# A change to a kernel

A Trainium2 kernel in raw Bass. Each change is traced through the code before it is run; then its result is given, and at the end why.

## The inputs

From the reference program:

~~~python
kernel_name = 'mk_gnn_resnorm_d2_gnn_r64_e0b596'
~~~

The reference program's inputs, by name, type and shape:

~~~text
x: float32 [100000, 32]
src: int32 [25000]
dst: int32 [25000]
edge_attr_16: float32 [25000, 16]
L0_gnn_drone_feat: float32 [64, 16]
L0_gnn_node_W: float32 [64, 32]
L0_gnn_node_b: float32 [64]
L0_gnn_drone_W: float32 [64, 16]
L0_gnn_drone_b: float32 [64]
L0_gnn_convW0: float32 [256, 64]
L0_gnn_att_src0: float32 [4, 64]
L0_gnn_att_dst0: float32 [4, 64]
L0_gnn_convb0: float32 [64]
L0_gnn_ln_g0: float32 [64]
L0_gnn_ln_b0: float32 [64]
L0_gnn_convW1: float32 [256, 64]
L0_gnn_att_src1: float32 [4, 64]
L0_gnn_att_dst1: float32 [4, 64]
L0_gnn_convb1: float32 [64]
L0_gnn_ln_g1: float32 [64]
L0_gnn_ln_b1: float32 [64]
L0_gnn_out_W: float32 [32, 64]
L0_gnn_out_b: float32 [32]
L1_gnn_W_bond: float32 [16, 1024]
L1_gnn_b_bond: float32 [1024]
L1_gnn_W_ih: float32 [96, 32]
L1_gnn_W_hh: float32 [96, 32]
L1_gnn_b_ih: float32 [96]
L1_gnn_b_hh: float32 [96]
~~~

## The kernel

This version passes the check below. Parts that the changes do not touch are left out, as marked.

~~~python
import numpy as np
import concourse.bass as bass
from concourse import mybir
from contextlib import ExitStack
F32 = mybir.dt.float32
I32 = mybir.dt.int32
ALU = mybir.AluOpType
ACT = mybir.ActivationFunctionType
AX = mybir.AxisListType
P = 128
N_NODES, N_EDGES = 100000, 25000
XF, HF, HEADS, BONDF, STEPS = 32, 64, 4, 16, 4
T = -(-N_EDGES // P)
# ... lines 14 to 17 left out
BT = 28
EB = T // BT
QB = BT // 4
PAY = 2 + BONDF
SORT_T, HEAD = 256, 64
MID, LIFT, IDX_BITS = N_NODES // 2, 256, 15
FAR = float(np.finfo(np.float32).max)
EPS = 1e-5
BIG = 1e30
PARTS = [(0, 512), (512, 384)]
UNITS = [(0, 2), (2, 2), (4, 2), (6, 1)]
ALL = 16 * T
K_ID, K_C64, K_C32 = (i * P for i in range(3))
K_J2, K_J4 = 4 * P, 4 * P + 2
K_IOTA = 4 * P + 6
K_EDGE = K_IOTA + 512
K_JUNK = K_EDGE + T
K_END = K_JUNK + T
W_H0A, W_H0B = 0, P
W_XW = [2 * P, 2 * P + 512]
W_IH = W_XW[1] + 512
W_HH = W_IH + 3 * P
W_COL = W_HH + 3 * P
(C_NODEB, C_DRONEB, C_OUTB, C_BIHR, C_BIHZ, C_BIHN, C_BHHR, C_BHHZ, C_BHHN) = range(9)
C_CONVB, C_G, C_B = [9, 12], [10, 13], [11, 14]
N_COL = 15
W_END = W_COL + N_COL
# ... lines 45 to 49 left out
V_DF = V_DW + P
V_END = V_DF + 1
D_WC = [0, P]
D_OA, D_OB = 2 * P, 3 * P
D_RS, D_RD = [4 * P, 4 * P + 24], [4 * P + 48, 4 * P + 72]
D_C0 = 4 * P + 96
D_BC = [D_C0 + 1, D_C0 + 2]
# ... lines 57 to 63 stand in the diff
        def sem(name):
            return ctx.enter_context(nc.semaphore(name))
        def dram(name, shape, dt):
            return nc.dram_tensor(name, shape, dt, kind="Internal").ap()
        lists = dram("lists", (2, HEAD + P * SORT_T), F32)
# ... lines 69 to 74 left out
        ht_dram = [dram(f"ht_dram{l}", (EB, P, QB * 512), F32) for l in range(2)]
        h1d_dram = dram("h1d_dram", (EB, P, QB * 256), F32)
        xs_dram = dram("xs_dram", (P, T * XF), F32)
        xt_dram = dram("xt_dram", (EB, P, QB * 256), F32)
# ... lines 79 to 81 left out
        wt = sb("wt", W_END)
        dv = sb("dv", D_END)
        r1 = sb("r1", T * HF)
        r2 = sb("r2", T * HF)
        r3 = sb("r3", 2 * QB * 512)
        stage = sb("stage", 2 * BT * HF)
        l12 = sb("l12", 12 * T)
        alpha = sb("alpha", 2 * T * HEADS)
        nst = sb("nst", PAY * T)
        small = sb("small", 23 * T + 5 * P + 300)
        ps = ctx.enter_context(nc.psum_tensor("ps", [P, 8, 512], F32))
        def k(c, n=P):
            return kc[:, c:c + n]
        ident = k(K_ID)
        def col(c):
            return wt[:, W_COL + c:W_COL + c + 1]
        def dcol(c):
            return dv[:, c:c + 1]
# ... lines 100 to 113 left out
        def barrier(eng, who, clear=()):
            ends[who] += 1
            eng.drain().then_inc(phase_ended, 1)
            if who == "sp":
# ... lines 118 to 120 left out
                eng.sem_inc(phase_begins, 1)
            else:
                eng.wait_ge(phase_begins, ends[who])
        def phase_sems(phase, names):
            return [nc.alloc_semaphore(name=f"{phase}_{n}") for n in names.split()]
        def phase_over(sems):
            for s in sems:
                nc.release_semaphore(s)
        def loop(eng, n, body):
            with eng.Fori(0, n // 2) as i:
                body(2 * i, i, 0)
                body(2 * i + 1, i, 1)
            body(n - 1, n // 2, 0)
# ... lines 134 to 142 left out
        x_in, h1_in, agg_in = sem("x_in"), sem("h1_in"), sem("agg_in")
# ... lines 144 to 149 left out
        prep_pe, prep_dve = sem("prep_pe"), sem("prep_dve")
        sentinel_ready = sem("sentinel_ready")
        fl, fl_pe = sem("fl"), sem("fl_pe")
        tl_d, tl_p = sem("tl_d"), sem("tl_p")
        sx, sx_act = sem("sx"), sem("sx_act")
# ... lines 155 to 160 stand in the diff
            sp.dma_start(wt[:], weights).then_inc(ld, 16)
            sp.dma_start(pw, prep).then_inc(ld, 16)
            sp.dma_start(src_t, src.rearrange("(p t) -> p t", t=T)).then_inc(ld_keys, 16)
            sp.dma_start(dst_t, dst.rearrange("(p t) -> p t", t=T)).then_inc(ld_keys, 16)
            sp.dma_start(pay_s[:, :, 2:PAY], attr.rearrange("(p t) c -> p t c", t=T)).then_inc(ld_pay, 16)
# ... lines 166 to 170 left out
        def prep_dve_(dve):
# ... lines 172 to 175 left out
            v.memset(dcol(D_EPS), EPS)
            dve.wait_ge(ld, 48)
            dve.wait_ge(prep_pe, 1)
            v.tensor_tensor(dcol(D_C0), ps[:, 0, 0:1], col(C_NODEB), ALU.add).then_inc(prep_dve, 1)
            dve.wait_ge(prep_dve, 1)
            v.tensor_tensor(dcol(D_C0), dcol(D_C0), col(C_DRONEB), ALU.add)
            for l in range(2):
                v.tensor_single_scalar(dv[:, D_WC[l]:D_WC[l] + P], ps[:, 1 + l, 0:P], 1.0 / HEADS, ALU.mult)
                v.tensor_copy(dv[:, D_RS[l]:D_RS[l] + 24], ps[:, 1 + l, 128:152])
# ... lines 185 to 197 stand in the diff
            mm(ps[:, 0, 0:1], pw[:, V_DW:V_DW + P], pw[:, V_DF:V_DF + 1], start=True, stop=True)
            for l in range(2):
                wh = [pw[:, V_WH[l] + h * P:V_WH[l] + (h + 1) * P] for h in range(HEADS)]
                for h in range(HEADS):
                    mm(ps[:, 1 + l, 0:P], wh[h], k(K_C64), start=h == 0, stop=h == HEADS - 1)
# ... lines 203 to 206 left out
                    mm(ps[:, 1 + l, 152:176], wh[h], pw[:, V_AD1[l] + 24 * h:V_AD1[l] + 24 * h + 24],
                       start=h == 0, stop=False)
                    mm(ps[:, 1 + l, 152:176], wh[h], pw[:, V_AD2[l] + 24 * h:V_AD2[l] + 24 * h + 24],
                       start=False, stop=h == HEADS - 1)
# ... lines 211 to 217 stand in the diff
        W = 2 * SORT_T
        pair = [r3[:, 2 * T + i * W:2 * T + (i + 1) * W] for i in range(2)]
        turn_sign = r3[:, 2 * T + 2 * W:2 * T + 2 * W + 7 * P].rearrange("p (k c) -> p k c", k=7)
        lay_f, lay_i = (r3[:, 3072 + i * 512:3584 + i * 512] for i in range(2))
        lay_i = lay_i.bitcast(I32)
        lay_g, lay_h = (r3[:, 4096 + i * 512:4608 + i * 512].bitcast(I32) for i in range(2))
        odd = r3[:, 5120:5121]
# ... lines 225 to 231 left out
        def sort_start(dve):
# ... lines 233 to 238 left out
            dve.sem_inc(pay_ready, 1)
# ... lines 240 to 244 left out
            chain_dv(dve, v.tensor_single_scalar(keyf, keyf, float(MID), ALU.subtract))
# ... lines 246 to 265 left out
        def sort_dve(dve):
# ... lines 267 to 277 left out
            def turn(sign):
                dve.sem_inc(s_turn, 1)
# ... lines 280 to 300 left out
            dve.sem_inc(lists_sorted, 1)
            dve.sem_inc(s_turn, 1)
# ... lines 303 to 335 left out
        dense_sems = phase_sems("dn", "in0 in1 sh0 sh1 sx0 sx1 tr xt hm h0 z2 s2 v2 l2 r2 f2 a2 h1 z3 s3 t1 t1e v3 l3 r3 f3 a3 "
# ... lines 337 to 340 left out
        phase_over(dense_sems)
        off = [0]
# ... lines 343 to 355 left out
        h2b, sq2, sq3, rs2, rs3 = wides[6:11]
# ... lines 357 to 362 left out
        def blk(ap, b):
            return ap[bass.ds(b, 1)].rearrange("o p f -> (o p) f")
# ... lines 365 to 368 left out
        class At:
# ... lines 370 to 375 left out
            def half(self, d):
# ... lines 377 to 394 left out
        def dense_sp(sp):
            def load(at_, d):
                sp.dma_start(xr[at_.ring(d, 2)], blk(x_blk, at_.block(d))).then_inc(n_in[at_.ring(d, 2)], 16)
            def body(at_):
                if at_.has(3):
                    after(sp, n_tr, at_, 1)
                    load(at_, 3)
                if at_.has(-2):
                    after(sp, n_t1e, at_, -2)
                    sp.dma_start(blk(h1_blk, at_.block(-2)), h1o[at_.ring(-2, 2)]).then_inc(n_sh[at_.ring(-2, 2)], 16)
                if at_.has(-4):
                    after(sp, n_t5e, at_, -4)
                    sp.dma_start(blk(x1_blk, at_.block(-4)), x1o[at_.ring(-4, 2)]).then_inc(n_sx[at_.ring(-4, 2)], 16)
            load(At(0, 0), 0)
            load(At(0, 0), 1)
# ... lines 410 to 413 left out
        def dense_pe(pe):
            mm, tr = nc.tensor.matmul, nc.tensor.transpose
            def body(at_):
                def split(first, weight, data, done):
                    for h in range(2):
                        m = mm(ps[:, first + h, :], weight[h] if isinstance(weight, tuple) else weight,
                               data[:, h * 512:(h + 1) * 512] if data.shape[1] > 512 else data, start=True, stop=True)
                    m.then_inc(done, 1)
                if at_.has(-1):
                    after(pe, n_h0, at_, -1)
                    after(pe, n_f2, at_, -2)
                    split(0, dv[:, D_WC[0]:D_WC[0] + P], hb[at_.ring(-1, 2)], n_z2)
                if at_.has(0):
                    after(pe, n_xt, at_, 0)
                    after(pe, n_t5e, at_, -4)
                    split(6, (wt[:, W_H0A:W_H0A + P], wt[:, W_H0B:W_H0B + P]), xt_b[at_.ring(0, 4)], n_hm)
                if at_.has(-1):
                    after(pe, n_s2, at_, -1)
                    after(pe, n_l3, at_, -3)
                    split(4, dv[:, D_J64:D_J64 + P], sq2, n_v2)
                if at_.has(-2):
                    after(pe, n_h1, at_, -2)
                    after(pe, n_f3, at_, -3)
                    split(2, dv[:, D_WC[1]:D_WC[1] + P], h1b[at_.ring(-2, 2)], n_z3)
                if at_.has(-3):
                    after(pe, n_h2, at_, -3)
                    after(pe, n_h0, at_, 0)
                    mm(ps[:, 6, :], k(K_C32), xt_b[at_.ring(-3, 4)], start=True, stop=False)
                    mm(ps[:, 6, :], dv[:, D_OA:D_OA + P], h2b[:, 0:512], start=False, stop=False)
                    mm(ps[:, 6, :], dv[:, D_OB:D_OB + P], h2b[:, 512:1024], start=False, stop=True).then_inc(n_x1, 1)
                if at_.has(-2):
                    after(pe, n_l2, at_, -1)
                    for j in range(8):
                        t = tr(ps[:, 4 + j // 4, j % 4 * P:(j % 4 + 1) * P],
                               h1b[at_.ring(-2, 2)][:, j * P:(j + 1) * P], ident)
                    t.then_inc(n_t1, 1)
                if at_.has(-3):
                    after(pe, n_s4, at_, -3)
                    mm(ps[:, 7, :], dv[:, D_J32:D_J32 + P], sq4, start=True, stop=True).then_inc(n_v4, 1)
                if at_.has(-2):
                    after(pe, n_s3, at_, -2)
                    after(pe, n_t1e, at_, -2)
                    split(4, dv[:, D_J64:D_J64 + P], sq3, n_v3)
                if at_.has(1):
                    pe.wait_ge(n_in[at_.ring(1, 2)], 16 * at_.half(1) + 16)
                    after(pe, n_h0, at_, 0)
                    after(pe, n_l4, at_, -3)
                    for j in range(4):
                        t = tr(ps[:, 7, j * P:(j + 1) * P], xr[at_.ring(1, 2)][:, j * P:(j + 1) * P], ident)
                    t.then_inc(n_tr, 1)
                if at_.has(-3):
                    after(pe, n_f4, at_, -3)
                    for j in range(4):
                        t = tr(ps[:, 6, j * P:(j + 1) * P], rs4[:, j * P:(j + 1) * P], ident)
                    t.then_inc(n_t5, 1)
            dense_rounds(pe, body)
        def dense_act(act):
            a = nc.scalar.activation
            def body(at_):
                def log(out_, in_, ready, at_d, done):
                    after(act, ready, at_, at_d)
                    a(out_, in_, ACT.Ln, bias=dcol(D_EPS)).then_inc(done, 1)
# ... lines 476 to 478 left out
                if at_.has(-1):
                    after(act, n_z2, at_, -1)
                    a(wide(sq2), two(0), ACT.Square, bias=dcol(D_BC[0])).then_inc(n_s2, 1)
                if at_.has(0):
                    after(act, n_hm, at_, 0)
                    after(act, n_h1, at_, -2)
                    a(wide(hb[at_.ring(0, 2)]), two(6), ACT.Identity, bias=dcol(D_C0)).then_inc(n_h0, 1)
                if at_.has(-1):
                    after(act, n_h1, at_, -2)
                    log(wide(rs2), two(4), n_v2, -1, n_l2)
                    power(rs2, n_l2, -1, n_r2)
                if at_.has(-2):
                    after(act, n_z3, at_, -2)
                    a(wide(sq3), two(2), ACT.Square, bias=dcol(D_BC[1])).then_inc(n_s3, 1)
                if at_.has(-3):
                    after(act, n_x1, at_, -3)
                    a(sq4, ps[:, 6, :], ACT.Square, bias=dcol(D_OBC)).then_inc(n_s4, 1)
# ... lines 496 to 501 left out
                if at_.has(1):
                    after(act, n_tr, at_, 1)
                    a(xt_b[at_.ring(1, 4)], ps[:, 7, :], ACT.Identity).then_inc(n_xt, 1)
# ... lines 505 to 508 left out
        def dense_dve(dve):
            v = nc.vector
            def scaled(at_, d, z, bias, rs, rooted, done):
                after(dve, rooted, at_, d)
                v.scalar_tensor_tensor(out=rs, in0=z, scalar=bias, in1=rs, op0=ALU.add, op1=ALU.mult).then_inc(done, 1)
            def shifted(at_, d, l, tn, scaled_, done):
                after(dve, scaled_, at_, d)
                v.tensor_scalar(tn, tn, col(C_G[l]), col(C_B[l]), ALU.mult, ALU.add).then_inc(done, 1)
# ... lines 517 to 519 left out
            def body(at_):
                if at_.has(-4):
                    after(dve, n_t5, at_, -4)
                    if at_.has(-6):
                        dve.wait_ge(n_sx[at_.ring(-4, 2)], 16 * at_.half(-4))
# ... lines 525 to 533 left out
                if at_.has(-2):
                    after(dve, n_t1, at_, -2)
                    if at_.has(-4):
                        dve.wait_ge(n_sh[at_.ring(-2, 2)], 16 * at_.half(-2))
# ... lines 538 to 623 left out
        def carry_pe(pe, kk, reverse=False):
# ... lines 625 to 627 left out
            tr(ps[0:kk, 6, 0:P], end_c[:, 0:kk], ident).then_inc(tl_p, 1)
            ntl["pe_d"] += 1
            pe.wait_ge(tl_d, ntl["pe_d"])
            tr(ps[:, 7, 0:kk], lanes[0:kk, (1 if reverse else 0):(1 if reverse else 0) + P],
               ident[0:kk, 0:kk]).then_inc(tl_p, 1)
            ntl["pe_d"] += 1
        y64 = r1[:].rearrange("p (f t) -> p f t", t=T)
        rows64 = r2[:].rearrange("p (t f) -> p t f", f=HF)
        xg = r1[:].rearrange("p (d t f) -> p d t f", d=2, f=XF)
        SB = BT * XF
        x1rows = r2[:, 0:T * XF].rearrange("p (t f) -> p t f", f=XF)
        stg = [stage[:, s * BT * HF:(s + 1) * BT * HF] for s in range(2)]
        ht = [r3[:, s * QB * 512:(s + 1) * QB * 512].rearrange("p (q h d c) -> p q h d c", q=QB, h=2, d=2)
              for s in range(2)]
        ht_flat = [r3[:, s * QB * 512:(s + 1) * QB * 512] for s in range(2)]
# ... lines 643 to 648 stand in the diff
            s_tr, s_xt, s_hm, s_ht, s_lg, s_l12, s_free, s_st, s_off = sems[4:]
            phase_over(sems)
            ahead_ht = 2 * l
            def sp_(sp):
                def load(b, slot):
                    if l == 0:
                        sp.dma_start(stg[slot].rearrange("p (d c) -> p d c", d=2),
                                     r1[:].rearrange("p (d c) -> p d c", d=2)[:, :, bass.ds(b * SB, SB)])\
                            .then_inc(s_in[slot], 16)
                    else:
                        sp.dma_start(stg[slot], r2[:, bass.ds(b * (BT * HF), BT * HF)])\
                            .then_inc(s_in[slot], 16)
                        sp.dma_start(ht[slot][:, :, :, 1, :],
                                     blk(h1d_dram, b).rearrange("p (q h c) -> p q h c", q=QB, h=2)
                                     ).then_inc(s_inh[slot], 16)
                def body(b, half, slot, ahead=True):
                    if ahead:
                        sp.wait_ge(s_l12, b + 1)
                        sp.sem_inc(s_off, 1)
                        sp.wait_ge((x_in, h1_in)[l], b + 2)
                        load(b + 1, 1 - slot)
                    sp.wait_ge(s_ht, QB * b + QB + ahead_ht)
                    sp.dma_start(blk(ht_dram[l], b), ht_flat[slot]).then_inc(s_st, 16)
                    if l == 0:
                        sp.dma_start(blk(xt_dram, b), xtb[slot]).then_inc(s_st, 16)
                    sp.wait_ge(s_st, (32 - 16 * l) * b + (32 - 16 * l))
                    sp.sem_inc(s_free, 1)
                sp.wait_ge((x_in, h1_in)[l], 1)
                sp.sem_inc(s_free, 2)
                load(0, 0)
                with sp.Fori(0, EB // 2) as i:
# ... lines 680 to 682 left out
            def pe_(pe):
                mm, tr = nc.tensor.matmul, nc.tensor.transpose
                def body(b, half, slot):
                    pe.wait_ge(s_in[slot], 16 * half + 16)
                    if l == 1:
                        pe.wait_ge(s_inh[slot], 16 * half + 16)
                    def logits(q):
                        pe.wait_ge(s_ht, QB * b + q + 1 + ahead_ht)
# ... lines 691 to 695 left out
                        m.then_inc(s_lg, 1)
                    for q in range(QB):
                        pe.wait_ge((s_xt, s_ht)[l], QB * b + q + 1)
                        if l == 0:
                            tr(ps[:, q % 2, 0:P], stg[slot][:, q * P:(q + 1) * P], ident)
                            tr(ps[:, q % 2, P:2 * P], stg[slot][:, SB + q * P:SB + (q + 1) * P],
                               ident).then_inc(s_tr, 1)
                            pe.wait_ge(s_xt, QB * b + q + 3)
                            rhs = xtb[slot][:, q * 256:(q + 1) * 256]
                            mm(ps[:, 2 + q % 2, 0:256], wt[:, W_H0A:W_H0A + P], rhs, start=True, stop=True)
                            mm(ps[:, 2 + q % 2, 256:512], wt[:, W_H0B:W_H0B + P], rhs,
                               start=True, stop=True).then_inc(s_hm, 1)
                        else:
                            tr(ps[:, q % 2, 0:P], stg[slot][:, (2 * q) * P:(2 * q + 1) * P], ident)
                            tr(ps[:, q % 2, P:2 * P], stg[slot][:, (2 * q + 1) * P:(2 * q + 2) * P],
                               ident).then_inc(s_tr, 1)
# ... lines 712 to 715 left out
            def act_(act):
                a = nc.scalar.activation
                def body(b, half, slot):
                    act.wait_ge(s_free, b + 1)
                    for q in range(QB):
                        act.wait_ge(s_tr, QB * b + q + 1)
                        if l == 0:
                            a(xtb[slot][:, q * 256:(q + 1) * 256], ps[:, q % 2, 0:256],
                              ACT.Identity).then_inc(s_xt, 1)
                            act.wait_ge(s_hm, QB * b + q + 1)
                            a(ht[slot][:, q].rearrange("p h d c -> p (h d c)"), ps[:, 2 + q % 2, :],
                              ACT.Identity, bias=dcol(D_C0)).then_inc(s_ht, 1)
                        else:
                            a(ht[slot][:, q, :, 0, :], ps[:, q % 2, 0:256].rearrange("p (h c) -> p h c", h=2),
                              ACT.Identity).then_inc(s_ht, 1)
                    act.wait_ge(s_lg, QB * b + QB)
                    a(l12v[:, :, bass.ds(b * BT, BT)],
                      ps[:, 4 + slot, 0:12 * BT].rearrange("p (t j) -> p j t", j=12),
                      ACT.Identity).then_inc(s_l12, 1)
                act.sem_inc((s_xt, s_ht)[l], 2)
                act.sem_inc(s_l12, 1)
                loop(act, EB, body)
            return sp_, pe_, act_, sems
        nsx = [0]
        nar = [r2[:, i * HEADS * T:(i + 1) * HEADS * T].rearrange("p (h t) -> p h t", h=HEADS) for i in range(7)]
        def softmax_dve(dve, l):
# ... lines 742 to 782 left out
            dve.sem_inc(sx_act, 1)
# ... lines 784 to 821 left out
        def gat_values(l):
            sems = phase_sems(f"v{l}", "in0 in1 mm pr fd y")
            s_in = sems[0:2]
            s_mm, s_pr, s_fd, s_y = sems[2:]
            phase_over(sems)
            PB = 2 * QB
            def sp_(sp):
                def load(b, slot):
                    sp.dma_start(ht_flat[slot], blk(ht_dram[l], b)).then_inc(s_in[slot], 16)
                def body(b, half, slot):
                    sp.wait_ge(s_y, PB * b + 1)
                    load(b + 1, 1 - slot)
                load(0, 0)
                with sp.Fori(0, EB // 2) as i:
                    body(2 * i, i, 0)
                    body(2 * i + 1, i, 1)
            def pe_(pe):
                mm = nc.tensor.matmul
                def body(b, half, slot):
                    pe.wait_ge(s_in[slot], 16 * half + 16)
                    for j in range(PB):
                        pe.wait_ge(s_pr, PB * b + j + 1)
                        for d in range(2):
                            m = mm(ps[:, 2 * (j % 2) + d, :], ht[slot][:, j // 2, j % 2, d, :],
                                   wt[:, W_XW[l]:W_XW[l] + 512], start=True, stop=True)
                        m.then_inc(s_mm, 1)
                loop(pe, EB, body)
            def dve_(dve):
# ... lines 850 to 858 left out
                def body(b, half, slot):
                    for j in range(PB):
                        g = j % 2
                        dve.wait_ge(s_mm, PB * b + j + 1)
                        v.tensor_tensor(
                            prod[g].rearrange("p (d u f) -> p d u f", d=2, u=2 * HEADS),
                            ps[:, 2 * g:2 * g + 2, :].rearrange("p d (u f) -> p d u f", u=2 * HEADS),
                            alv[:, :, bass.ds(b * BT + 2 * j, 2), :].rearrange("p d t h -> p d (t h)")
                            .unsqueeze(3).broadcast_to([P, 2, 2 * HEADS, HF]),
                            ALU.mult).then_inc(s_pr, 1)
                        if j:
                            finish(b, j - 1)
                    finish(b, PB - 1)
                dve.sem_inc(s_pr, 2)
                loop(dve, EB, body)
            return sp_, pe_, dve_, sems
        nscn = [0]
        steps = nst[:, 0:16 * T]
        def tile_flags(dve, flag):
            nc.vector.tensor_copy(steps.rearrange("p (i t) -> p i t", t=T),
                                  flag.unsqueeze(1).broadcast_to([P, 16, T])).then_inc(sc, 1)
# ... lines 880 to 893 left out
        def gat_post(l):
            sems = phase_sems(f"p{l}", "in0 in1 sel tmp row tr st z zc sq v sd rs rt re r tn rl hn to oe free dma")
            s_in = sems[0:2]
# ... lines 897 to 906 left out
            def sp_(sp):
                def load(b, slot):
                    if l == 0:
                        sp.dma_start(res[slot].rearrange("p (q h c) -> p q h c", q=QB, h=2),
                                     blk(ht_dram[0], b).rearrange("p (q h d c) -> p q h d c", q=QB, h=2, d=2)
                                     [:, :, :, 1, :]).then_inc(s_in[slot], 16)
                    else:
                        sp.dma_start(res[slot], blk(h1d_dram, b)).then_inc(s_in[slot], 16)
                        sp.dma_start(xin[slot].rearrange("p (q c) -> p q c", q=QB),
                                     blk(xt_dram, b).rearrange("p (q d c) -> p q d c", q=QB, d=2)
                                     [:, :, 1, :]).then_inc(s_in[slot], 16)
                def body(b, half, slot, ahead=True):
                    if ahead:
                        sp.wait_ge(s_oe, NU * b + 2)
                        load(b + 1, 1 - slot)
                    if l == 0:
                        sp.wait_ge(s_hn, NU * b + NU)
                        sp.dma_start(blk(h1d_dram, b), hout[slot]).then_inc(s_dma, 16)
                        sp.wait_ge(s_dma, 16 * b + 16)
                        sp.sem_inc(s_free, 1)
                if l == 0:
                    sp.sem_inc(s_free, 2)
                for part, c in zip(psel, (0, 1024)):
                    sp.dma_start(part, sel[0:8, c:c + part.shape[1]]).then_inc(s_sel, 16)
                load(0, 0)
                with sp.Fori(0, EB // 2) as i:
                    body(2 * i, i, 0)
                    body(2 * i + 1, i, 1)
                body(EB - 1, EB // 2, 0, ahead=False)
            def pe_(pe):
# ... lines 937 to 996 left out
            def act_(act):
                a = nc.scalar.activation
                def body(b, half, slot):
                    for i, couple in couples:
                        w = NU * b + i
                        def stats(kk):
                            for g, q0, nq in couple:
                                act.wait_ge(s_v, per * w + 2 * kk + g + 1)
                                a(prs[g][:, 0:4 * nq], ps[:, 4 + g, 0:4 * nq], ACT.Sqrt,
                                  bias=dcol(D_EPS)).then_inc(s_sd, 1)
# ... lines 1007 to 1013 left out
                        for g, q0, nq in couple:
                            act.wait_ge(s_z, per * w + g + 1)
                            a(psq[g][:, 0:nq * 256], ps[:, 2 + g, 0:nq * 256], ACT.Square,
                              bias=dcol(D_BC[l])).then_inc(s_sq, 1)
                            a(pzc[g][:, 0:nq * 256], ps[:, 2 + g, 0:nq * 256], ACT.Identity,
                              bias=dcol(D_BC[l])).then_inc(s_zc, 1)
# ... lines 1020 to 1024 left out
                        if l == 1:
                            for g, q0, nq in couple:
                                m = nq * P
                                act.wait_ge(s_z, 2 * w + 2 + g + 1)
                                a(psq[g][:, 0:m], ps[:, 6 + g, 0:m], ACT.Square,
                                  bias=dcol(D_OBC)).then_inc(s_sq, 1)
                                a(pzc[g][:, 0:m], ps[:, 6 + g, 0:m], ACT.Identity,
                                  bias=dcol(D_OBC)).then_inc(s_zc, 1)
                            stats(1)
                loop(act, EB, body)
            def dve_(dve):
# ... lines 1036 to 1083 left out
        off[0] = 0
# ... lines 1085 to 1112 left out
        def dgru_sp(sp):
            def load(t, s):
                sp.dma_start(gxr[s], blk(x1_blk, 3 * t + s)).then_inc(gi[s], 16)
# ... lines 1116 to 1335 left out
        def init_sp(sp):
            def load(b, slot):
                sp.dma_start(stg[slot].rearrange("p (d c) -> p d c", d=2),
                             r1[:].rearrange("p (d c) -> p d c", d=2)[:, :, bass.ds(b * SB, SB)])\
                    .then_inc(mi[slot], 16)
# ... lines 1341 to 1350 left out
            def body(b, half, slot):
                pe.wait_ge(mi[slot], 16 * half + 16)
                pe.wait_ge(mi_cp, 2 * b + 1)
                for d in range(2):
                    for q in range(QB):
                        t = tr(ps[:, 2 * d + q // 4, (q % 4) * P:(q % 4 + 1) * P],
                               stg[slot][:, d * SB + q * P:d * SB + (q + 1) * P], ident)
                t.then_inc(mi_tr, 1)
# ... lines 1359 to 1361 left out
            def body(b, half, slot):
                act.wait_ge(mi_tr, b + 1)
                for o, d in ((hs, 0), (hd, 1)):
                    for p, (c, n) in enumerate(PARTS):
                        last_ = a(o[:, bass.ds(b * SB + c, n)], ps[:, 2 * d + p, 0:n], ACT.Identity)
                last_.then_inc(mi_cp, 2)
# ... lines 1368 to 1370 left out
        mg_mm, mg_v, mg_pr, mg_rd, mg_y = (sem(f"mg_{n}") for n in ("mm", "v", "pr", "rd", "y"))
# ... lines 1372 to 1376 left out
        def msg_sp(sp):
            def load(b, slot):
                sp.dma_start(hq[slot], hd[:, bass.ds(b * SB, SB)]).then_inc(mg[slot], 16)
# ... lines 1380 to 1416 left out
            def body(b, half, slot):
                pe.wait_ge(mg[slot], 16 * half + 16)
                for q in range(QB):
                    msg_pe_group(pe, 0, b, hq[slot], q)
            loop(pe, EB, body)
        def msg_dve(dve):
            def body(b, half, slot):
                for q in range(QB):
                    msg_dve_group(dve, 0, b, q)
# ... lines 1426 to 1445 left out
            def body(b, half, slot):
                dve.wait_ge(r_free, EB * m + b + 1)
                form_rows(dve, b, slot, r_tmp, r_row, EB * m)
# ... lines 1449 to 1453 left out
            def body(b, half, slot):
                sp.wait_ge(r_row, EB * m + b + 1)
                sp.dma_start(agg_tab[0:EP, :].rearrange("(p t) f -> p (t f)", t=T)
                             [:, bass.ds(b * SB, SB)], ering[slot]).then_inc(r_st, 16)
                sp.wait_ge(r_st, 16 * EB * m + 16 * b + 16)
                sp.sem_inc(r_free, 1)
# ... lines 1460 to 1485 left out
        def srcgru_act(act, m):
            s = es
            a = nc.scalar.activation
            def body(b, half, slot):
                for p, (c, n) in enumerate(PARTS):
                    w = 2 * EB * m + 2 * b + p
                    act.wait_ge(s["tr"], w + 1)
                    a(e_at[p], ps[:, 4 * p + 3, 0:n], ACT.Identity).then_inc(s["at"], 1)
                for p, (c, n) in enumerate(PARTS):
                    w = 2 * EB * m + 2 * b + p
                    act.wait_ge(s["mm"], 4 * w + 1)
                    a(e_r[p], ps[:, 4 * p, 0:n], ACT.Sigmoid, bias=dcol(D_BR)).then_inc(s["rz"], 1)
                    act.wait_ge(s["mm"], 4 * w + 2)
                    a(e_z[p], ps[:, 4 * p + 1, 0:n], ACT.Sigmoid, bias=dcol(D_BZ)).then_inc(s["rz"], 1)
                for p, (c, n) in enumerate(PARTS):
                    act.wait_ge(s["u"], 2 * EB * m + 2 * b + p + 1)
                    a(e_n[p], e_u[p], ACT.Tanh, bias=col(C_BIHN)).then_inc(s["n"], 1)
# ... lines 1503 to 1512 left out
        def new_state(dve, s, w, p, old, new, dc):
            v = nc.vector
            dve.wait_ge(s["n"], w + 1)
            v.tensor_tensor(e_d[p], old, e_n[p], ALU.subtract).then_inc(s["dc"], 1)
# ... lines 1517 to 1521 left out
        def srcgru_dve(dve, m):
            def body(b, half, slot):
                form_rows(dve, b, slot, es["tmp"], es["row"], EB * m)
                for p in range(2):
                    new_input(dve, es, 2 * EB * m + 2 * b + p, p, 4 * p + 2, 4 * p + 3,
                              6 * EB * m + 6 * b + p + 1)
                for p, (c, n) in enumerate(PARTS):
                    h = hs[:, bass.ds(b * SB + c, n)]
                    new_state(dve, es, 2 * EB * m + 2 * b + p, p, h, h, 6 * EB * m + 6 * b + 2 * p + 3)
            if m == 0:
                dve.sem_inc(es["h"], 2)
            loop(dve, EB, body)
        ed = {n: sem(f"d_{n}") for n in ("in0", "in1", "tr", "at", "mm", "rz", "u", "n", "dc", "h", "st", "free")}
        fring = [stage[:, (2 + s) * SB:(3 + s) * SB] for s in range(2)]
        def dst_sp(sp, m):
            s = ed
            def load(b, slot):
                sp.wait_ge(agg_in, EB * m + b + 1)
                sp.dma_start(fring[slot], ag[:, bass.ds(b * SB, SB)]).then_inc(s[f"in{slot}"], 16)
            def body(b, slot, ahead=True):
                sp.wait_ge(s["h"], 2 * EB * m + 2 * b + 4)
                sp.dma_start(hd[:, bass.ds(b * SB, SB)], hq[slot]).then_inc(s["st"], 16)
                sp.wait_ge(s["st"], 16 * EB * m + 16 * b + 16)
                sp.sem_inc(s["free"], 1)
                if ahead:
                    load(b + 2, slot)
# ... lines 1548 to 1556 left out
            def body(b, half, slot):
                before = gru(b, half, slot)
                for q in range(QB):
                    if before[q]:
                        before[q]()
                    msg(b - 1, 1 - slot, q)
# ... lines 1563 to 1570 left out
        def dst_pe(pe, m):
            s = ed
            mm, tr = nc.tensor.matmul, nc.tensor.transpose
            def gru(b, half, slot):
                def parts(p):
# ... lines 1576 to 1578 left out
                    def turn():
                        if p == 0:
                            pe.wait_ge(s[f"in{slot}"], 16 * (4 - slot) * m + 16 * half + 16)
# ... lines 1582 to 1601 left out
        def dst_act(act, m):
            s = ed
            a = nc.scalar.activation
            def body(b, half, slot):
                for p, (c, n) in enumerate(PARTS):
                    w = 2 * EB * m + 2 * b + p
                    act.wait_ge(s["tr"], w + 1)
                    a(e_at[p], ps[:, 0, 0:n], ACT.Identity).then_inc(s["at"], 1)
                    act.wait_ge(s["mm"], 4 * w + 1)
                    a(e_r[p], ps[:, 0, 0:n], ACT.Sigmoid, bias=dcol(D_BR)).then_inc(s["rz"], 1)
                    act.wait_ge(s["mm"], 4 * w + 2)
                    a(e_z[p], ps[:, 1, 0:n], ACT.Sigmoid, bias=dcol(D_BZ)).then_inc(s["rz"], 1)
                    act.wait_ge(s["u"], w + 2)
                    a(e_n[p], e_u[p], ACT.Tanh, bias=col(C_BIHN)).then_inc(s["n"], 1)
            loop(act, EB, body)
        def dst_dve(dve, m):
            s = ed
            def gru(b, half, slot):
                def parts(p):
# ... lines 1621 to 1624 left out
                    def second():
                        if p == 0:
                            dve.wait_ge(s["free"], EB * m + b + 1)
# ... lines 1628 to 1630 left out
            if m == 0:
                dve.sem_inc(s["u"], 1)
                dve.sem_inc(s["h"], 2)
                dve.sem_inc(s["free"], 2)
# ... lines 1635 to 1648 left out
        def final_pe(pe):
            mm, tr = nc.tensor.matmul, nc.tensor.transpose
            def body(b, half, slot):
                for p, (c, n) in enumerate(PARTS):
                    w = 2 * b + p
                    pe.wait_ge(fs["y"], w + 1)
                    mm(ps[:, 4 * p, 0:n], k(K_C32), e_u[p], start=True, stop=True).then_inc(fs["c"], 1)
# ... lines 1656 to 1662 left out
                for p, (c, n) in enumerate(PARTS):
                    pe.wait_ge(fs["rs"], 2 * b + p + 1)
                    tr(ps[0:n // XF, 4 * p + 1, P:2 * P], f_rs[p], ident).then_inc(fs["rt"], 1)
# ... lines 1666 to 1679 left out
        def final_act(act):
            a = nc.scalar.activation
            def body(b, half, slot):
                for p, (c, n) in enumerate(PARTS):
                    act.wait_ge(fs["c"], 2 * b + p + 1)
                    a(e_z[p], ps[:, 4 * p, 0:n], ACT.Square).then_inc(fs["sq"], 1)
                    a(e_r[p], ps[:, 4 * p, 0:n], ACT.Identity).then_inc(fs["zc"], 1)
                for p, (c, n) in enumerate(PARTS):
                    act.wait_ge(fs["v"], 2 * b + p + 1)
                    a(f_rs[p], ps[:, 4 * p + 1, 0:n // XF], ACT.Sqrt, bias=dcol(D_EPS)).then_inc(fs["sd"], 1)
                for p, (c, n) in enumerate(PARTS):
                    act.wait_ge(fs["rt"], 2 * b + p + 1)
                    a(f_rt[p], ps[0:n // XF, 4 * p + 1, P:2 * P], ACT.Identity).then_inc(fs["re"], 1)
            loop(act, EB, body)
        def final_dve(dve):
            v = nc.vector
            def body(b, half, slot):
                for p, (c, n) in enumerate(PARTS):
                    v.tensor_tensor(e_u[p], x1s[:, bass.ds(b * SB + c, n)], hs[:, bass.ds(b * SB + c, n)],
                                    ALU.add).then_inc(fs["y"], 1)
                for p, (c, n) in enumerate(PARTS):
# ... lines 1701 to 1703 left out
                for p, (c, n) in enumerate(PARTS):
# ... lines 1705 to 1708 left out
                for p, (c, n) in enumerate(PARTS):
                    dve.wait_ge(fs["to"], 2 * b + p + 1)
                    v.tensor_copy(fin_rows[:, bass.ds(b * SB + c, n)], ps[:, 4 * p + 2, 0:n])\
                        .then_inc(fs["oe"], 1)
                dve.wait_ge(fs["oe"], 2 * b + 2)
# ... lines 1714 to 1720 stand in the diff
        @block.sync
        def _(sp):
            prep_sp(sp)
            barrier(sp, "sp")
# ... lines 1725 to 1728 left out
            sp.sem_inc(dense_done, 1)
            barrier(sp, "sp", dense_sems)
            for log, val, post in ((log0, val0, post0), (log1, val1, post1)):
                log[0](sp)
                barrier(sp, "sp", log[-1])
# ... lines 1734 to 1738 left out
            barrier(sp, "sp", gru_sems)
# ... lines 1740 to 1787 left out
        def _(act):
# ... lines 1789 to 1791 left out
            for l, (log, val, post) in enumerate(((log0, val0, post0), (log1, val1, post1))):
                log[2](act)
# ... lines 1794 to 1811 left out
        def _(dve):
            prep_dve_(dve)
            barrier(dve, "dve")
            sort_dve(dve)
            dense_dve(dve)
# ... lines 1817 to 1822 stand in the diff
                if l == 0:
                    flags_dve(dve, 1)
                tile_flags(dve, ns_f)
                barrier(dve, "dve")
                scan_y(dve, HF)
# ... lines 1828 to 1849 left out
        def _(pool):
            def scatter(table, index, rows, done):
                for t in range(T):
                    nc.gpsimd.indirect_dma_start(table, bass.IndirectOffsetOnAxis(ap=index(t), axis=0),
                                                 rows(t), None).then_inc(done, 16)
            def gather(rows, table, index, done):
                for t in range(T):
                    nc.gpsimd.indirect_dma_start(rows(t), None, table,
                                                 bass.IndirectOffsetOnAxis(ap=index(t), axis=0)).then_inc(done, 16)
            def scatter_blocks(table, index, rows, done, before):
                for t in range(T):
                    if t % BT == 0:
                        pool.wait_ge(rows_ready, before + t // BT + 1)
# ... lines 1863 to 1865 left out
            def gather_blocks(parts, arrived):
                for t in range(T + 1):
                    if t == T or (t > BT and t % BT == 4):
                        b = (t - 1) // BT if t == T else t // BT - 1
                        pool.wait_ge((got_even, got_odd)[b % 2], counts[b % 2])
                        pool.sem_inc(arrived, 1)
                    if t == T:
                        break
                    for rows, table, index in parts:
                        nc.gpsimd.indirect_dma_start(
                            rows(t), None, table, bass.IndirectOffsetOnAxis(ap=index(t), axis=0)
                        ).then_inc((got_even, got_odd)[t // BT % 2], 16)
# ... lines 1878 to 1984 left out
~~~

## The check

Each version is built for the chip and then run in the instruction-level simulator with its race detector on. The run must end, and the outputs must be finite and agree with the reference within bounds. A version can fail by a data race, a semaphore race, a deadlock, NaN or inf, wrong values, a read of memory that it has not written, or a refusal by the build. The simulator fills memory that was never written with NaN and refuses most reads of bytes that still belong to an earlier tile.

## Change 1, to the kernel above

~~~diff
--- before.py
+++ after.py
@@ -57,7 +57,9 @@
 D_OBC, D_EPS, D_BR, D_BZ, D_NBZ = D_C0 + 3, D_C0 + 4, D_C0 + 5, D_C0 + 6, D_C0 + 7
 D_J64 = D_C0 + 8
 D_J32 = D_J64 + P
-D_END = D_J32 + P
+D_XL = [D_J32 + P, D_J32 + P + 48]
+D_LC = D_J32 + P + 96
+D_END = D_LC + 24
 def build(nc, x, src, dst, attr, consts, weights, prep, bondw, sel, out):
     ctx = ExitStack()
     with ctx:
@@ -155,6 +157,7 @@
         sc = sem("sc")
         pw = r1[:, 0:V_END]
         fill = alpha[:, 0:128]
+        h0t = r3[:, 2 * T:2 * T + 2 * P]
         pos_fill = alpha[:, 128:128 + NP // P].bitcast(I32)
         def prep_sp(sp):
             sp.dma_start(kc[:], consts).then_inc(ld, 16)
@@ -185,13 +188,16 @@
                 v.tensor_copy(dv[:, D_RD[l]:D_RD[l] + 24], ps[:, 1 + l, 152:176])
                 v.tensor_copy(dcol(D_BC[l]), ps[:, 1 + l, 176:177])
             v.tensor_copy(dv[:, D_OA:D_OA + 2 * P], ps[:, 3, 0:2 * P])
+            v.tensor_copy(h0t, ps[:, 4, 0:2 * P])
             v.tensor_tensor(dv[:, D_J64:D_J64 + P], ident, k(K_C64), ALU.subtract)
             v.tensor_tensor(dv[:, D_J32:D_J32 + P], ident, k(K_C32), ALU.subtract)
             v.tensor_copy(dcol(D_OBC), ps[:, 3, 256:257])
             v.tensor_tensor(dcol(D_BR), col(C_BIHR), col(C_BHHR), ALU.add)
             v.tensor_tensor(dcol(D_BZ), col(C_BIHZ), col(C_BHHZ), ALU.add).then_inc(prep_dve, 1)
             dve.wait_ge(prep_dve, 2)
-            v.tensor_single_scalar(dcol(D_NBZ), dcol(D_BZ), -1.0, ALU.mult)
+            v.tensor_single_scalar(dcol(D_NBZ), dcol(D_BZ), -1.0, ALU.mult).then_inc(prep_dve, 1)
+            dve.wait_ge(prep_pe, 2)
+            v.tensor_copy(dv[:, D_XL[0]:D_XL[0] + 120], ps[:, 5, 0:120])
         def prep_pe_(pe):
             mm = nc.tensor.matmul
             pe.wait_ge(ld, 48)
@@ -211,7 +217,19 @@
                 mm(ps[:, 1 + l, 176:177], k(K_C64), col(C_CONVB[l]), start=True, stop=True)
             mm(ps[:, 3, 0:P], pw[:, V_OA:V_OA + P], k(K_C32), start=True, stop=True)
             mm(ps[:, 3, P:2 * P], pw[:, V_OB:V_OB + P], k(K_C32), start=True, stop=True)
-            mm(ps[:, 3, 256:257], k(K_C32), col(C_OUTB), start=True, stop=True).then_inc(prep_pe, 1)
+            mm(ps[:, 3, 256:257], k(K_C32), col(C_OUTB), start=True, stop=True)
+            for h in range(2):
+                w = nc.tensor.transpose(ps[:, 4, h * P:(h + 1) * P],
+                                        wt[:, (W_H0A, W_H0B)[h]:(W_H0A, W_H0B)[h] + P], ident)
+            w.then_inc(prep_pe, 1)
+            pe.wait_ge(prep_dve, 3)
+            for d, r in ((0, D_RS[0]), (1, D_RD[0])):
+                for h in range(2):
+                    mm(ps[:, 5, 48 * d + 24 * h:48 * d + 24 * h + 24], h0t[:, h * P:(h + 1) * P], dv[:, r:r + 24],
+                       start=True, stop=True)
+            c0 = dcol(D_C0).broadcast_to([P, P])
+            mm(ps[:, 5, 96:120], c0, dv[:, D_RS[0]:D_RS[0] + 24], start=True, stop=False)
+            mm(ps[:, 5, 96:120], c0, dv[:, D_RD[0]:D_RD[0] + 24], start=False, stop=True).then_inc(prep_pe, 1)
         src_t, dst_t = r3[:, 0:T].bitcast(I32), r3[:, T:2 * T].bitcast(I32)
         pay_s = nst[:].rearrange("p (t c) -> p t c", c=PAY)
         pay_si = nst[:].bitcast(I32).rearrange("p (t c) -> p t c", c=PAY)
@@ -643,6 +661,88 @@
         xtb = [r2[:, s * QB * 256:(s + 1) * QB * 256] for s in range(2)]
         l12v = l12[:].rearrange("p (j t) -> p j t", j=12)
         alv = alpha[:].rearrange("p (d t h) -> p d t h", d=2, h=HEADS)
+        def gat_logits0():
+            sems = phase_sems("g0", "in0 in1 tr xt hm ht lg l12 free st off")
+            s_in = sems[0:2]
+            s_tr, s_xt, s_hm, s_ht, s_lg, s_l12, s_free, s_st, s_off = sems[2:]
+            phase_over(sems)
+            COUPLES = [(0, 2), (2, 2), (4, 2), (6, 1)]
+            NC = len(COUPLES)
+            def sp_(sp):
+                def load(b, slot):
+                    sp.dma_start(stg[slot].rearrange("p (d c) -> p d c", d=2),
+                                 r1[:].rearrange("p (d c) -> p d c", d=2)[:, :, bass.ds(b * SB, SB)])\
+                        .then_inc(s_in[slot], 16)
+                def body(b, half, slot, ahead=True):
+                    if ahead:
+                        sp.wait_ge(s_tr, NC * b + 1)
+                        sp.sem_inc(s_off, 1)
+                        sp.wait_ge(x_in, b + 2)
+                        load(b + 1, 1 - slot)
+                    sp.wait_ge(s_ht, NC * b + NC)
+                    sp.dma_start(blk(ht_dram[0], b), ht_flat[slot]).then_inc(s_st, 16)
+                    sp.dma_start(blk(xt_dram, b), xtb[slot]).then_inc(s_st, 16)
+                    sp.wait_ge(s_st, 32 * b + 32)
+                    sp.sem_inc(s_free, 1)
+                sp.wait_ge(x_in, 1)
+                sp.sem_inc(s_free, 2)
+                load(0, 0)
+                with sp.Fori(0, EB // 2) as i:
+                    body(2 * i, i, 0)
+                    body(2 * i + 1, i, 1)
+                body(EB - 1, EB // 2, 0, ahead=False)
+            def pe_(pe):
+                mm, tr = nc.tensor.matmul, nc.tensor.transpose
+                def body(b, half, slot):
+                    pe.wait_ge(s_in[slot], 16 * half + 16)
+                    for c, (q0, nq) in enumerate(COUPLES):
+                        w, g = NC * b + c, c % 2
+                        pe.wait_ge(s_xt, w + 1)
+                        for q in range(nq):
+                            for d in range(2):
+                                t = tr(ps[:, g, (2 * q + d) * P:(2 * q + d + 1) * P],
+                                       stg[slot][:, d * SB + (q0 + q) * P:d * SB + (q0 + q + 1) * P], ident)
+                        t.then_inc(s_tr, 1)
+                        pe.wait_ge(s_xt, w + 3)
+                        pe.wait_ge(s_ht, w + 1)
+                        rhs = xtb[slot][:, q0 * 256:(q0 + nq) * 256]
+                        for h in range(2):
+                            m = mm(ps[:, 2 + 2 * g + h, 0:nq * 256], wt[:, (W_H0A, W_H0B)[h]:(W_H0A, W_H0B)[h] + P],
+                                   rhs, start=True, stop=True)
+                        m.then_inc(s_hm, 1)
+                        if c == 0:
+                            pe.wait_ge(s_l12, b + 1)
+                        for q in range(q0, q0 + nq):
+                            for d in range(2):
+                                m = mm(ps[:, 6 + slot, 48 * q:48 * q + 48],
+                                       xtb[slot][:, q * 256 + d * P:q * 256 + (d + 1) * P],
+                                       dv[:, D_XL[d]:D_XL[d] + 48], start=d == 0, stop=d == 1)
+                    m.then_inc(s_lg, 1)
+                loop(pe, EB, body)
+            def act_(act):
+                a = nc.scalar.activation
+                def body(b, half, slot):
+                    act.wait_ge(s_free, b + 1)
+                    for c, (q0, nq) in enumerate(COUPLES):
+                        w, g = NC * b + c, c % 2
+                        act.wait_ge(s_tr, w + 1)
+                        a(xtb[slot][:, q0 * 256:(q0 + nq) * 256], ps[:, g, 0:nq * 256], ACT.Identity).then_inc(s_xt, 1)
+                        act.wait_ge(s_hm, w + 1)
+                        a(ht[slot][:, q0:q0 + nq].rearrange("p q h d c -> p h q (d c)"),
+                          ps[:, 2 + 2 * g:4 + 2 * g, 0:nq * 256].rearrange("p h (q e) -> p h q e", q=nq),
+                          ACT.Identity, bias=dcol(D_C0)).then_inc(s_ht, 1)
+                act.sem_inc(s_xt, 2)
+                act.sem_inc(s_ht, 2)
+                loop(act, EB, body)
+            def dve_(dve):
+                def body(b, half, slot):
+                    dve.wait_ge(s_lg, b + 1)
+                    nc.vector.tensor_tensor(
+                        l12v[:, :, bass.ds(b * BT, BT)], ps[:, 6 + slot, 0:12 * BT].rearrange("p (t j) -> p j t", j=12),
+                        dv[:, D_LC:D_LC + 12].unsqueeze(2).broadcast_to([P, 12, BT]), ALU.add).then_inc(s_l12, 1)
+                dve.sem_inc(s_l12, 2)
+                loop(dve, EB, body)
+            return sp_, pe_, act_, dve_, sems
         def gat_logits(l):
             sems = phase_sems(f"g{l}", "in0 in1 inh0 inh1 tr xt hm ht lg l12 free st off")
             s_in, s_inh = sems[0:2], sems[2:4]
@@ -1714,7 +1814,7 @@
                 dve.sem_inc(rows_ready, 1)
             dve.wait_ge(fs["ld"], 32)
             loop(dve, EB, body)
-        log0, log1 = gat_logits(0), gat_logits(1)
+        log0, log1 = gat_logits0(), gat_logits(1)
         val0, val1 = gat_values(0), gat_values(1)
         post0, post1 = gat_post(0), gat_post(1)
         block = ctx.enter_context(nc.Block())
@@ -1817,6 +1917,8 @@
             barrier(dve, "dve")
             flags_dve(dve, 0)
             for l, (log, val, post) in enumerate(((log0, val0, post0), (log1, val1, post1))):
+                if l == 0:
+                    log[3](dve)
                 barrier(dve, "dve")
                 softmax_dve(dve, l)
                 val[2](dve)
~~~

### Trace

1. The diff, hunk by hunk.
   - Constants: `D_XL`, `D_LC` are added and `D_END` grows by 120 columns of `dv`.
   - `h0t` names `r3[:, 2*T:2*T+2*P]`.
   - `prep_dve_`: a copy of PSUM bank 4 to `h0t`, an increment of `prep_dve` on the `D_NBZ` line, a wait `prep_pe` 2, and a copy of bank 5 to `dv`.
   - `prep_pe_`: two transposes into bank 4, a wait `prep_dve` 3, and small matmuls into bank 5.
   - `gat_logits0`: new programs for SP, PE, ACT and DVE. Banks 0-1 hold transposes, 2-5 hidden rows, 6-7 logits. Semaphores are `in0 in1 tr xt hm ht lg l12 free st off`.
   - `log0` is now `gat_logits0()`, and DVE runs `log[3]` when `l == 0`.

2. Space. T = 196, EB = 7, QB = 7. Bytes per partition: r1 50176, r2 50176, r3 28672, stage 14336, l12 9408, alpha 6272, nst 14112, small 21792, which sum to 194944. `kc`, if it is K_END wide, takes 1422 columns, 5688 bytes; `wt` takes 2063 columns, 8252. `D_END` moves from 872 to 992 columns, so `dv` takes 3968. The total is 212852. The Trainium skill's SBUF page puts the usable part at about 208 KiB, 212992 bytes. The printed buffers fit with 140 bytes left; lines 79 to 81 are not printed.

3. Prep columns. `D_XL[0]` starts at 872, `D_XL[1]` at 920, `D_LC` at 968, and the end is 992. The copy of `ps[:, 5, 0:120]` covers 872 to 991. PE writes 48*d + 24*h, giving 0, 24, 48, 72, then 96:120. Every copied column is written.

4. Prep order. Is `h0t` ready for PE? DVE copies bank 4 after `dve.wait_ge(prep_pe, 1)`, and that increment now sits on the last transpose. Both the copy and the `D_RS`, `D_RD`, `D_C0` writes precede the third `prep_dve` increment on DVE, a strict FIFO, and an explicit wait on 2 intervenes after the copy. PE waits 3 before reading. DVE reads bank 5 after `prep_pe` 2, which is on PE's last matmul. PE's wait needs DVE's third increment, which precedes DVE's wait for 2, so there is no cycle. `h0t` occupies r3 columns 392 to 647, beyond the keys in 0 to 391. Of the named sort buffers `pair[0]` overlaps it, but `sort_dve` follows the barrier.

5. Prep values. `h0t` half h is the transposed hidden weight, so `h0t_h.T @ RS` is weight times RS, a [128, 24] block per half. The broadcast `c0` as stationary operand gives the constant term on every partition, first with `start=True`, then added with `start=False` in the same columns. Bank 5 bits of finished columns may be cleared, but their data stay. The folding of the linear layer into the logits is sound as far as printed lines show.

6. Banks of the new loop. With nq = 2, transposes fill 512 columns of bank g. Hidden rows fill 512 columns of banks 2+2g and 3+2g. The last couple has nq = 1, so it uses 256 columns. Logits end at 48*6+48 = 336 = 12*28 columns of bank 6+slot. All stay within a bank. ACT's output view `p h q (d c)` merges adjacent d and c, leaving three free dims, and matches its input shape.

7. PE reuse. `s_xt` and `s_ht` both begin at 2 by `act.sem_inc(s_xt, 2)` and `act.sem_inc(s_ht, 2)`. For window w = 4b+c, `pe.wait_ge(s_xt, w + 1)` means w-1 copies are done, so window w-2 has left bank g. `s_xt` w+3 means w+1 copies, so window w is in `xtb`. `pe.wait_ge(s_ht, w + 1)` means window w-2 has left its hidden banks. At w = 0 the preload passes both; at w = 14 windows up to 12 are required; at w = 27 windows up to 25. These uses account for the preload of 2.

8. Logit bank reuse. `s_l12` also starts at 2, so PE at block b waits for DVE to finish block b-2. `s_lg` b+1 gates DVE after PE's last logit matmul. For b = 6 the slot is 0, last used by block 4, and the wait is 7, meaning five blocks read. This closes. DVE reads one PSUM input and one SBUF input, which is legal.

9. Input ring. SP reloads `stg[1-slot]` after `s_tr` reaches 4b+1. PE has then transposed window 0 of block b, after every transpose of block b-1. Matmuls complete in program order by the TensorE page of the Trainium skill, so the old slot has been read.

10. Does SP's store wait for the whole block? The line is `sp.wait_ge(s_ht, NC * b + NC)`, followed by the DMA of `ht_flat[slot]` and that of `xtb[slot]`. `s_ht` equals 2 plus the finished hidden windows.
    - b = 0: the wait is 4, met after two windows. Windows 2 and 3, q = 4, 5 and 6 of `ht[0]`, need not be written.
    - b = 3: the wait is 16, met after 14 windows, while the block ends at 16.
    - b = 6: the wait is 28, met after 26 of 28.
    The old program waited on `QB * b + QB + ahead_ht`, with `ahead_ht = 2 * l`. For l = 0 its `s_ht` was not preloaded, because `act.sem_inc((s_xt, s_ht)[l], 2)` chose `s_xt`. For l = 1 the preload was matched by 2. The new version preloads but leaves the target unadjusted.

11. Could another wait on SP supply the missing order? Before it in the same body stand only `s_tr` at 4b+1, an increment of `s_off`, `x_in` at b+2 and the load of the next block. `s_tr` at 4b+1 shows the first transpose group only, and gather arrival says nothing of ACT. On the final block `ahead=False` removes even these. After the wait, `s_st` tracks the DMA itself, and `s_free` only protects block b+2. ACT for windows 2 and 3 waits on `s_tr` and `s_hm`, neither raised by SP. So the store's read of `ht_flat[slot]` and ACT's writes of the last two couples are unordered. For `xtb`, window 3 (q = 6) is likewise not guaranteed: the second `s_ht` increment follows only the copies of windows 0 and 1 on ACT.

12. Remaining places. ACT's overwrite of `xtb[slot]` at block b is safe against PE's logits of b-2, because `s_tr` for block b follows them in PE order. DVE runs `log[3]` before its phase barrier, and `log[-1]` is still the semaphore list. `log1` is a four-tuple whose index 3 is never called as a program. No program of `gat_logits0` waits on `s_off`.

13. Weighing. The space margin is thin but sufficient on the printed widths. The store wait short by two is present in all seven blocks: a DMA reads SBUF that ACT is still to write, with nothing ordering them. The race detector is expected to report it before any stale value could reach the comparison, so a data race is the forecast.

Verdict before the run: it fails with a data race (chance of passing: 3 in 100).

### Result

The version was refused by the build.

~~~text
AssertionError: ran out of SBUF while allocating tensor small (dt.float32[128, 5448]); need 21792B, have 21760B (base=207584, top=229344)
  line 2084, in kernel: build(nc, *args, out)
  line 93, in build: small = sb("small", 23 * T + 5 * P + 300)
  line 82, in sb: return ctx.enter_context(nc.sbuf_tensor(name, [P, words], F32))
~~~

## Trying a fix

The message says that `small` needs 21792 bytes and 21760 remain between base 207584 and top 229344, so the build is 32 bytes short. `small` has its old size; the change widened `dv` from 872 to 992 columns, 480 bytes, through `D_END = D_LC + 24`. The logit add reads only `D_LC` to `D_LC + 12`, so the last 12 columns are never used. Dropping them removes 48 bytes, or 32 if widths are rounded up to 32 bytes. The copy from bank 5 must stop at 108 with them. This touches no buffer whose users are left out. Steps 10 and 11 also hold: `s_ht` starts at 2, yet the store waits for `NC * b + NC`, two windows early. A repair has to add that 2, as `ahead_ht` does in `gat_logits(1)`.

~~~diff
--- before.py
+++ after.py
@@ -60,5 +60,5 @@
 D_XL = [D_J32 + P, D_J32 + P + 48]
 D_LC = D_J32 + P + 96
-D_END = D_LC + 24
+D_END = D_LC + 12
 def build(nc, x, src, dst, attr, consts, weights, prep, bondw, sel, out):
     ctx = ExitStack()
@@ -198,5 +198,5 @@
             v.tensor_single_scalar(dcol(D_NBZ), dcol(D_BZ), -1.0, ALU.mult).then_inc(prep_dve, 1)
             dve.wait_ge(prep_pe, 2)
-            v.tensor_copy(dv[:, D_XL[0]:D_XL[0] + 120], ps[:, 5, 0:120])
+            v.tensor_copy(dv[:, D_XL[0]:D_XL[0] + 108], ps[:, 5, 0:108])
         def prep_pe_(pe):
             mm = nc.tensor.matmul
@@ -680,5 +680,5 @@
                         sp.wait_ge(x_in, b + 2)
                         load(b + 1, 1 - slot)
-                    sp.wait_ge(s_ht, NC * b + NC)
+                    sp.wait_ge(s_ht, NC * b + NC + 2)
                     sp.dma_start(blk(ht_dram[0], b), ht_flat[slot]).then_inc(s_st, 16)
                     sp.dma_start(blk(xt_dram, b), xtb[slot]).then_inc(s_st, 16)
~~~

`dv` now ends at column 980, 3920 bytes, or 3936 when rounded to 32, so at least 21792 bytes should remain for `small`; the fit may be exact. The store waits reach 30 in block 6, which equals 2 plus 28 windows, so none is unreachable, and the last hidden window also implies its copy into `xtb`. The remaining risk lies in faults that the refused build hid. Chance of passing: 82 in 100.

The patched version passed the check.

The pass confirms that trimming `dv` ends the refusal; the patched version was not run on a chip. The patch cures the fault and gives up no part of the change. The added 2 was not tested alone, so no run proves it. "This touches no buffer whose users are left out" is too strong: `dv` likely has readers in left-out lines, but only columns that the change had added were removed.

## Why change 1 failed

The allocator's rule decides the case: each buffer must end at or below its top, and where buffers are stacked one above the other, as here, a buffer's growth beyond what rounding absorbs lifts the base of every later one. `dv` is allocated before `small`. Without the growth of 480 bytes, 22240 would have remained and `small` would have fitted with 448 spare; that slack protected it before the change.

On a chip. The build refuses this version, so no program exists and nothing reaches a chip.

The trace in hindsight. Step 2 went wrong. It reached 212852 bytes against 212992 and concluded "The printed buffers fit with 140 bytes left". The figure 212992 comes from the SBUF page's "about 208 KiB", an approximate limit, and was used as exact.

The message's base exceeds the printed buffers before `small`, 191060 bytes, by 16524. That is likely the 16384-byte scratch plus 140 bytes of rounding and other allocations. Its top is 32 below 224 KiB (229376).

The sign of danger was on the page: a nominal margin of only 140 bytes after the growth of 480, and 5688 and 8252 are not multiples of 32. Step 13 nevertheless called the margin "sufficient".

Steps 10 and 11 describe a second fault that the printed lines support. The refused build never ran it, and the patched version removes it along with the first, so no run showed the forecast data race. Step 11 understates it, since `xtb` for window 2 is as unguaranteed as for window 3.

To carry over. When a change enlarges an SBUF buffer in a nearly full kernel, work out the margin that remains after the growth, and treat a margin of a few hundred bytes against the approximate 208 KiB as undecided, because rounding and small reserves can consume it. The nominal margin of 140 bytes was refused here, while the patched version, with 188 by the same sum, was built.
